# A change to a kernel

A Trainium2 kernel in Tile. Each change is traced through the code before it is run; then its result is given, and at the end why.

## The inputs

From the reference program:

~~~python
kernel_name = 'mk_decoder_preln_d2_seqx_r4_4db693'
~~~

The reference program's inputs, by name, type and shape:

~~~text
x: float32 [8, 256, 256]
ctx_2048: float32 [8, 256, 512]
itok_Bx1_68_817: int32 [8, 1]
L0_attn_Wq: float32 [256, 256]
L0_attn_bq: float32 [256]
L0_attn_Wk: float32 [256, 256]
L0_attn_bk: float32 [256]
L0_attn_Wv: float32 [256, 256]
L0_attn_bv: float32 [256]
L0_attn_Wo: float32 [256, 256]
L0_attn_bo: float32 [256]
L0_xattn_b: float32 [256]
L0_ffn_gate_w: float32 [256, 8]
L0_ffn_experts: float32 [8, 256, 256]
L1_attn_Wq: float32 [256, 256]
L1_attn_Wk: float32 [256, 256]
L1_attn_Wv: float32 [256, 256]
L1_attn_Wo: float32 [256, 256]
L1_xattn_Wq: float32 [256, 1024]
L1_xattn_Wkv: float32 [512, 2048]
L1_xattn_null_kv: float32 [2, 64]
L1_xattn_Wout: float32 [1024, 256]
L1_xattn_ln_scale: float32 [256]
L1_xattn_ln_bias: float32 [256]
L1_ffn_router_DE: float32 [256, 8]
L1_ffn_w1_eDF: float32 [8, 256, 704]
L1_ffn_w3_eDF: float32 [8, 256, 704]
L1_ffn_w2_eFD: float32 [8, 704, 256]
L1_ffn_ws1_DF: float32 [256, 704]
L1_ffn_ws3_DF: float32 [256, 704]
L1_ffn_ws2_FD: float32 [704, 256]
~~~

## The kernel

This version passes the check below. Parts that the changes do not touch are left out, as marked.

~~~python
import math
from contextlib import ExitStack
from functools import partial
import numpy as np
import concourse.bass as bass
import concourse.tile as tile
from concourse import mybir
from concourse._compat import with_exitstack
from concourse.masks import make_identity
F32 = mybir.dt.float32
BF16 = mybir.dt.bfloat16
I32 = mybir.dt.int32
# ... lines 13 to 18 left out
P = 128
B, S, D = 8, 256, 256
NT = B * S // P
H, HD = 16, 16
HP = 32
CTX = 512
XH, XD = 16, 64
E = 8
TOP = S // E
FF = 704
FCH = [(i, min(P, FF - i)) for i in range(0, FF, P)]
NFC = len(FCH)
SLOTS = NT + E - 1
FIRST = 2 * FF
TILES = NT + E // 2
# ... lines 34 to 40 stand in the diff
    keep = ctx.enter_context(tc.tile_pool(name="keep", bufs=1))
    dram = ctx.enter_context(tc.tile_pool(name="dram", bufs=1, space=DRAM))
    odd_i, filled_i, rare_i = (keep.tile([P, 1], I32, name=n) for n in ("odd_i", "filled_i", "rare_i"))
    pos_i = keep.tile([P, NT], I32, name="pos_i")
    exp_i = keep.tile([P, PAIRED + 2 * (TILES - PAIRED)], I32, name="exp_i")
    xs = dram.tile([TILES * P, D], F32, name="xs")
    packs = dram.tile([E, P, 2 * FIRST + NFC * D], F32, name="packs")
    yo = dram.tile([(TILES - COMMON + 1) * P, D], F32, name="yo")
    stored = plain(tc, a, out, dram, odd_i, filled_i, rare_i, pos_i, exp_i, xs, packs, yo)
# ... lines 50 to 60 left out
    one = ctx.enter_context(tc.tile_pool(name="o1", bufs=1))
    work = ctx.enter_context(tc.tile_pool(name="o2", bufs=2))
    mm = ctx.enter_context(tc.tile_pool(name="omm", bufs=2, space=PSUM))
# ... lines 64 to 126 left out
):
# ... lines 128 to 136 left out
    def weights(name, f, queue):
        w = wa.tile([P, 2, f], F32, name=name)
        if queue is not None:
# ... lines 140 to 179 left out
        to = packs[e, :, : 2 * FIRST].rearrange("p (c f) -> p c f", c=2)
# ... lines 181 to 184 left out
        to, w2 = packs[e, :, 2 * FIRST :].rearrange("p (c d) -> p c d", d=D), a["L1_ffn_w2_eFD"][e]
        nc.sync.dma_start(to[:, :full, :], w2[: full * P].rearrange("(c p) d -> p c d", p=P))
        nc.sync.dma_start(to[:tail, full, :], w2[full * P :])
    def norm_stats(views, eps, pool, tag):
# ... lines 189 to 191 left out
        for i, v in enumerate(views):
# ... lines 193 to 201 left out
    def layernorm_T(b, work, mm, bufs=2):
        xn = work.tile([P, 2, D], F32, tag="xn", name="xn", bufs=bufs)
        mv, rs = norm_stats([x[:, 2 * b + t, :] for t in range(2)], 1e-5, small, "ln")
        for t in range(2):
            last = normed(xn[:, t, :], x[:, 2 * b + t, :], mv, rs, t)
        return last, transposed(xn, work, mm, "xnT", bufs=bufs)
# ... lines 208 to 212 left out
    def transposed(rows, work, mm, tag, dst=None, bufs=2):
        ps = mm.tile([P, 2, 2 * P], F32, tag="mm", name="tr")
        for t in range(2):
            for c in range(2):
                nc.tensor.transpose(ps[:, c, t * P : (t + 1) * P], rows[:, t, c * P : (c + 1) * P], ident)
        if dst is None:
            dst = work.tile([P, 2, 2 * P], F32, tag=tag, name=tag, bufs=bufs)
        nc.scalar.copy(dst, ps)
        return dst
# ... lines 222 to 233 left out
    class Core:
# ... lines 235 to 241 left out
        def scores(self, step):
            c, kt, q0 = self.queries(step)
            n = S - q0
            st = scp.tile([P, 4, 2, S], F32, tag="sc", name="st")
            for r in range(4):
                rows = slice(HP * r, HP * r + HP)
                nc.tensor.matmul(
                    st[:, r, :, :n],
                    self.kT[rows, c, bass.ts(kt, P)],
                    self.qm[rows, :, c, q0:],
                    start=True,
                    stop=True,
                )
            pTs = []
            for k in range(2):
                pT = work.tile([P, 2, 2, S], F32, tag="pT", name="pT", bufs=4)
                kb = {} if self.bias is None else {"bias": self.bias[:, kt : kt + 1]}
                nc.scalar.activation(
                    pT[:, :, :, :n], st[:, 2 * k : 2 * k + 2, :, :n], AF.Exp, scale=self.scale, **kb
                )
                if self.causal:
                    nc.gpsimd.affine_select(
                        out=pT[:, :, :, :P],
                        in_=pT[:, :, :, :P],
                        compare_op=ALU.is_ge,
                        fill=0.0,
                        base=0,
                        pattern=[[0, 2], [0, 2], [1, P]],
                        channel_multiplier=-1,
                    )
                pTs.append(pT)
            self.exps[step] = pTs
        def values(self, step):
            c, kt, q0 = self.queries(step)
            if kt == 0:
                self.o, self.begun = op.tile([P, 2, S], F32, tag="o", name="o"), {}
            o, pTs = self.o, self.exps.pop(step)
            for m in range(2):
                for j in range(4):
# ... lines 281 to 288 left out
                    if kt == 0 and m == 0:
                        self.begun[j] = made
                    else:
                        tc.add_manual_dep(
                            made.ins, self.begun[j].ins.name, after, reason="it clears the bank's marks"
# ... lines 294 to 296 left out
    after = mybir.DependencyInfo(mybir.DependencyClass.NoSync, mybir.DependencyReason.DATA)
# ... lines 298 to 311 left out
    def rotary(qk, t, layer, work):
# ... lines 313 to 320 left out
        if layer == 0:
# ... lines 322 to 336 left out
    class SelfAttention:
        def __init__(self, b, layer, w, wo, bias, v_pad):
            self.b, self.layer, self.w, self.wo, self.bias, self.v_pad = b, layer, w, wo, bias, v_pad
        def load(self):
            if self.layer == 0 and self.b > 1:
                load_x(self.b)
            if self.layer == 1:
                pack(self.b)
        def stats(self):
            self.mv, self.rs = norm_stats([x[:, 2 * self.b + t, :] for t in range(2)], 1e-5, small, "ln")
        def norm(self):
            self.xn = work.tile([P, 2, D], F32, tag="xn", name="xn")
            for t in range(2):
                self.head = normed(self.xn[:, t, :], x[:, 2 * self.b + t, :], self.mv, self.rs, t)
        def rows(self):
            self.xnT = transposed(self.xn, work, mm, "xnT")
            self.qkr = work.tile([P, 2, 2 * D], F32, tag="qkr", name="qkr")
        def projected(self, ps, t, lo, hi):
            for c in range(2):
                product(ps, self.xnT[:, c, bass.ts(t, P)], self.w[:, c, lo:hi], c == 0, c == 1)
        def heads(self, t):
            qk = mm.tile([P, 2 * D], F32, tag="mm", name="qk")
            self.projected(qk, t, 0, 2 * D)
            qc, qs = rotary(qk, t, self.layer, work)
            if self.bias is not None:
                nc.gpsimd.tensor_tensor(qc, qc, self.bias[0][:, t, :], ALU.add)
            if not t:
                nc.gpsimd.tensor_tensor(self.qkr[:, t, :], qc, qs, ALU.add)
            self.parts = qc, qs
        def joined(self):
            nc.vector.tensor_tensor(self.qkr[:, 1, :], *self.parts, ALU.add)
        def vals(self, t):
            v = mm.tile([P, 2 * D], F32, tag="mm", name="v")
            self.projected(v[:, :D], t, 2 * D, 3 * D)
            put_values(nc.scalar.copy, self.v_pad, t, v[:, :D])
        def begin(self):
            kT = transposed(self.qkr[:, :, D:], work, mm, "kT")
            qps = mm.tile([P, 2, S], F32, tag="mm", name="qps")
            for t in range(2):
                for c in range(2):
                    nc.tensor.transpose(qps[:, c, bass.ts(t, P)], self.qkr[:, t, bass.ts(c, P)], ident)
            qm = masked_queries(work, qps, mask2)
            mine = dens[:, 2 * self.layer, 2 * self.b : 2 * self.b + 2]
            self.core = Core(kT, qm, self.v_pad, 1.0 / math.sqrt(HD), self.layer == 1, None, mine)
        def biased(self):
            if self.bias is not None:
# ... lines 383 to 385 left out
        def out(self, t):
            b, attT = self.b, self.core.attT
            xt = x[:, 2 * b + t, :]
            ps = mm.tile([P, 2 * D], F32, tag="mm", name="ao")[:, :D]
# ... lines 390 to 413 left out
    class CrossAttention:
        def __init__(self, b, v_pad):
            self.b, self.v_pad = b, v_pad
        def load(self):
            self.kT = work.tile([P, 2, S], F32, tag="memk", name="memk")
            nc.sync.dma_start(self.kT, a["ctx_T"][self.b, :D].rearrange("(c p) t -> p c t", p=P))
            self.mem = work.tile([P, 2, D], F32, tag="memv", name="memv")
            nc.sync.dma_start(self.mem, a["ctx_2048"][self.b, :, D:].rearrange("(t p) f -> p t f", p=P))
        def vals(self):
            for t in range(2):
                put_values(nc.gpsimd.tensor_copy, self.v_pad, t, self.mem[:, t, :])
        def stats(self):
            self.mv, self.rs = norm_stats([x[:, 2 * self.b + t, :] for t in range(2)], 1e-5, small, "ln")
        def norm(self):
            self.xn = work.tile([P, 2, D], F32, tag="xn", name="xnx")
            for t in range(2):
                normed(self.xn[:, t, :], x[:, 2 * self.b + t, :], self.mv, self.rs, t)
        def begin(self):
            b = self.b
            qps = mm.tile([P, 2, S], F32, tag="mm", name="qpsx")
            for t in range(2):
                for c in range(2):
                    nc.tensor.transpose(qps[:, c, bass.ts(t, P)], self.xn[:, t, bass.ts(c, P)], ident)
            qm = masked_queries(work, qps, mask2a[:, b, :])
            mine = dens[:, 1, 2 * b : 2 * b + 2]
            self.core = Core(self.kT, qm, self.v_pad, HD**-0.5, False, kbias[:, b, :], mine)
        def out(self):
            b = self.b
            ps = mm.tile([P, 2, D], F32, tag="mm", name="oR")
            for t in range(2):
                for c in range(2):
                    nc.tensor.transpose(ps[:, t, bass.ts(c, P)], self.core.attT[:, c, bass.ts(t, P)], ident)
# ... lines 446 to 449 left out
    padv = [padded_values(pads, f"padv{i}", engine) for i, engine in enumerate((nc.vector, nc.gpsimd))]
    work = first.enter_context(tc.tile_pool(name="aw", bufs=2))
    banks = ExitStack()
    mm = banks.enter_context(tc.tile_pool(name="amm", bufs=3, space=PSUM))
# ... lines 454 to 457 left out
    def turn():
        for t in range(2):
            qc, qs = rotary(bs[:, :2, :].rearrange("p i d -> p (i d)"), t, 0, work)
            nc.vector.tensor_tensor(turned[:, t, :], qc, qs, ALU.add)
    def add_up():
        ps = mm.tile([P, 2 * D], F32, tag="mm", name="ps")[:, :D]
# ... lines 464 to 469 left out
    one = w_exp.enter_context(tc.tile_pool(name="b1", bufs=1, side="right"))
    bwork = w_exp.enter_context(tc.tile_pool(name="b2", bufs=2, side="right"))
# ... lines 472 to 475 left out
    def expert_tables():
        nc.sync.dma_start(gate, a["L0_ffn_gate_w"].rearrange("(c p) e -> p c e", p=P))
        nc.gpsimd.dma_start(experts, a["L0_ffn_experts"].rearrange("e (c p) f -> p e c f", p=P))
        zero = one.tile([P, D], F32, name="zero")
        nc.gpsimd.memset(zero, 0.0)
        nc.gpsimd.dma_start(xs.rearrange("(s p) d -> p s d", p=P), zero.unsqueeze(1).to_broadcast([P, TILES, D]))
        nc.gpsimd.dma_start(
            ye[COMMON * P :].rearrange("(s p) d -> p s d", p=P), zero.unsqueeze(1).to_broadcast([P, TILES - COMMON, D])
        )
# ... lines 485 to 495 stand in the diff
            nc.tensor.transpose(kps[:, h, :P], key[:, bass.ts(h, P)], ident)
        nc.vector.tensor_copy(keycol, kps[:, :, 0])
        for h in range(2):
            nc.vector.tensor_scalar(later[:, h, :], key, keycol[:, h : h + 1], None, ALU.is_gt)
        num_i = one.tile([P, S], I32, name="num_i")
        nc.gpsimd.iota(num_i, [[1, S]], base=0, channel_multiplier=0)
        nc.vector.tensor_copy(num, num_i)
    def chosen_experts(b0, nb):
        xn = bwork.tile([P, 2 * nb, D], F32, tag="xnb", name="xnb")
        g = bwork.tile([P, nb, 2, E], F32, tag="g", name="g")
        for b in range(nb):
            mv, rs = norm_stats([x[:, 2 * (b0 + b) + t, :] for t in range(2)], 1e-5, small, "ln")
            yield
# ... lines 509 to 517 stand in the diff
                    product(lg[:, t, :E], xnT[:, c, bass.ts(t, P)], gate[:, c, :], c == 0, c == 1)
            nc.vector.tensor_scalar(g[:, b], lg[:, :, :E], 1e-6, None, ALU.max)
            yield
        gt = bwork.tile([P, 2, nb, E], F32, tag="gt", name="gt")
        for it in range(8):
            cs = mm.tile([P, nb, E], F32, tag="mm", name="cs")
            for t in range(2):
                product(cs, ones, g[:, :, t, :], t == 0, t == 1)
            rc = bwork.tile([P, nb, E], F32, tag="rc", name="rc")
            nc.vector.reciprocal(rc, cs)
            nc.vector.tensor_tensor(g, g, rc.unsqueeze(2).to_broadcast([P, nb, 2, E]), ALU.mult)
            rsum = bwork.tile([P, nb, 2], F32, tag="rsum", name="rsum")
            nc.vector.tensor_reduce(rsum, g, AX.X, ALU.add)
            rr = bwork.tile([P, nb, 2], F32, tag="rr", name="rr")
# ... lines 532 to 535 left out
        vps = mm.tile([nb * E, S], F32, tag="mm", name="vps")
        for t in range(2):
            nc.tensor.transpose(vps[:, bass.ts(t, P)], gt[:, t].rearrange("p b e -> p (b e)"), ident)
        v = bwork.tile([nb * E, S], F32, tag="v", name="v")
        nc.scalar.copy(v, vps)
        top = bwork.tile([nb * E, 2, TOP], F32, tag="top", name="top")
        place = bwork.tile([nb * E, TOP], U32, tag="place", name="place")
# ... lines 543 to 551 left out
        idx_row = bwork.tile([P, nb, S], F32, tag="idx_row", name="idx_row")
# ... lines 553 to 555 left out
        by_half = bwork.tile([2 * nb, 2, P], F32, tag="by_half", name="by_half")
        nc.sync.dma_start(by_half, slots.rearrange("k (q s) -> q k s", s=P))
        yield
        cps = mm.tile([P, 2, 2 * nb], F32, tag="mm", name="cps")
        for k in range(2):
            nc.tensor.transpose(cps[:, k, :], by_half[:, k, :], ident[: 2 * nb, : 2 * nb])
        col = bwork.tile([P, 2, 2 * nb], F32, tag="col", name="col")
        nc.vector.tensor_copy(col, cps)
        over = bwork.tile([P, 2 * nb], F32, tag="over", name="over")
        weight = bwork.tile([P, 2 * nb], F32, tag="weight", name="weight")
        apart = mybir.DependencyInfo(mybir.DependencyClass.Sync, mybir.DependencyReason.DATA)
        picks = []
        def picked(b):
            pick = bwork.tile([P, 2, S], F32, tag="pick", name="pick")
            for t in range(2):
                nc.gpsimd.tensor_scalar(pick[:, t, :], idx_row[:, b, :], tokid[:, t : t + 1], None, ALU.is_equal)
            picks.append(pick)
        picked(0)
        yield
        for b in range(nb):
            pick, put = picks[b], bwork.tile([P, 2, S], F32, tag="put", name="put")
            rps = mm.tile([P, 2, S], F32, tag="mm", name="rps")
            for c in range(2):
                for t in range(2):
                    product(rps[:, c, :], xn[:, 2 * b + t, bass.ts(c, P)], pick[:, t, :], t == 0, t == 1)
            rT = bwork.tile([P, 2, S], F32, tag="rT", name="rT")
            rows_made = nc.scalar.copy(rT, rps)
            yield
            y = mm.tile([P, 2, D], F32, tag="mm", name="y")
            for e in range(E):
                rows = slice(TOP * (e % 4), TOP * (e % 4) + TOP)
                for c in range(2):
                    nc.tensor.matmul(
                        y[rows, e // 4, :],
# ... lines 590 to 594 left out
            for h in range(2):
                q = 2 * b + h
                junk = bwork.tile([P, S], F32, tag="junk", name="junk")
# ... lines 598 to 613 left out
            ys = bwork.tile([P, 2, D], F32, tag="ys", name="ys")
# ... lines 615 to 620 left out
            back = mm.tile([P, 2, D], F32, tag="mm", name="back")
# ... lines 622 to 627 left out
    units = []
    for b in range(0, B, 2):
        for i in range(2):
            units.append(SelfAttention(b + i, 0, wqkv0, wo0, (turned, offset), padv[i]))
        for i in range(2):
            units.append(CrossAttention(b + i, padv[i]))
    wqkv1, wo1 = weights("l1_wqkv", 3 * D, None), weights("l1_wo", D, None)
    sin1 = const.tile([P, 2, HD], F32, name="sin1")
    for b in range(B):
        units.append(SelfAttention(b, 1, wqkv1, wo1, None, padv[b % 2]))
    nc8 = XH // 2
    def weights_x():
        w_exp.close()
        wd = ctx.enter_context(tc.tile_pool(name="wd", bufs=1, side="right"))
        wproj = ExitStack()
        ctxs = wproj.enter_context(tc.tile_pool(name="ctxs", bufs=1, side="right"))
        wp = wproj.enter_context(tc.tile_pool(name="wp", bufs=1, side="right"))
        wkv_x = wp.tile([P, CTX // P, 2 * XH * XD], F32, name="wkv_x")
        wq_x = wp.tile([P, 2, XH * XD], F32, name="wq_x")
        wout_x = wd.tile([P, XH * XD // P, D], F32, name="wout_x")
        nc.gpsimd.dma_start(wkv_x, a["L1_xattn_Wkv"].rearrange("(c p) f -> p c f", p=P))
        nc.gpsimd.dma_start(wq_x, a["L1_xattn_Wq"].rearrange("(c p) f -> p c f", p=P))
        nc.gpsimd.dma_start(wout_x, a["L1_xattn_Wout"].rearrange("(c p) f -> p c f", p=P))
        nkv = a["L1_xattn_null_kv"]
        nkrow = wd.tile([P, XD], F32, name="nkrow")
        nc.sync.dma_start(nkrow, nkv[0:1, :].to_broadcast([P, XD]))
        nvcol = wd.tile([P, 1], F32, name="nvcol")
        for g in range(2):
            nc.sync.dma_start(nvcol[XD * g : XD * (g + 1), :], nkv[1:2, :].rearrange("o d -> d o"))
        lns = wd.tile([P, D], F32, name="lns")
        nc.sync.dma_start(lns, a["L1_xattn_ln_scale"].rearrange("(o d) -> o d", o=1).to_broadcast([P, D]))
        lnb = wd.tile([P, D], F32, name="lnb")
        nc.sync.dma_start(lnb, a["L1_xattn_ln_bias"].rearrange("(o d) -> o d", o=1).to_broadcast([P, D]))
        return wd, ctxs, wproj, wkv_x, wq_x, wout_x, nkrow, nvcol, lns, lnb
    def tables_x(wd, wq_x, wout_x, nkrow, nvcol):
        wn = wd.tile([P, 2, 2, XD], F32, name="wn")
        nc.gpsimd.memset(wn, 0.0)
        for k in range(2):
            byk = work.tile([P, XH, XD], F32, tag="pT", name="byk", bufs=4)
            nc.vector.tensor_tensor(
                byk,
                wq_x[:, k, :].rearrange("p (h d) -> p h d", d=XD),
                nkrow.unsqueeze(1).to_broadcast([P, XH, XD]),
                ALU.mult,
            )
            for i in range(2):
                nc.vector.tensor_reduce(
                    wn[:, k, :, HP * i : HP * i + nc8 // 2],
                    byk.rearrange("p (c i g) d -> p i g c d", i=2, g=2)[:, i],
                    AX.X,
                    ALU.add,
                )
        own = wd.tile([P, 2], F32, name="own")
        nc.vector.tensor_reduce(own, ident.rearrange("p (g w) -> p g w", g=2), AX.X, ALU.add)
        nc.vector.tensor_tensor(own, own, nvcol.to_broadcast([P, 2]), ALU.mult)
        nvs = work.tile([P, nc8, P], F32, tag="pT", name="nvs", bufs=4)
        nc.gpsimd.memset(nvs, 0.0)
        for c in range(nc8):
            at = HP * (c % 2) + c // 2
            nc.vector.tensor_copy(nvs[:, c, at : at + XD + 1 : XD], own)
        nvw = wd.tile([P, D], F32, name="nvw")
        ps = mm.tile([P, 2, S], F32, tag="mm", name="nvw")
        for c in range(nc8):
            nc.tensor.matmul(ps[:, 0, :], nvs[:, c, :], wout_x[:, c, :], start=c == 0, stop=c == nc8 - 1)
        nc.vector.tensor_copy(nvw, ps[:, 0, :])
        hot = wd.tile([P, nc8, HP], F32, name="hot8")
        nc.gpsimd.memset(hot, 0.0)
        for i in range(2):
            nc.gpsimd.memset(hot.rearrange("p c w -> p (c w)")[:, HP * i : nc8 * HP : 2 * HP + 1], 1.0)
        return wn, nvw, hot
    plan = {}
    def beside(n, k, at, *made):
        plan.setdefault((n, k), []).append((at, made))
    def run(n, k, early):
        for at, made in sorted(plan.get((n, k), ()), key=lambda p: p[0]):
            if (at == EARLY) == early:
                for one_made in made:
                    one_made()
# ... lines 706 to 720 stand in the diff
        else:
            beside(n - 1, 0, 80, u.stats, u.vals)
            beside(n - 1, 1, EARLY, u.norm)
# ... lines 724 to 743 stand in the diff
        for n, k, at in (pieces, pieces, sooner, soonest)[i]:
            beside(4 * i + 4 + n, k, at, partial(next, made, None))
    for u in units[:2]:
        u.stats()
        u.norm()
# ... lines 749 to 769 stand in the diff
        if n == 2:
            nc.sync.dma_start(wqkv1, a["l1_wqkv"].rearrange("(c p) f -> p c f", p=P))
            nc.sync.dma_start(wo1, a["l1_wo"].rearrange("(c p) f -> p c f", p=P))
            nc.sync.dma_start(sin1, a["sin_halves"].rearrange("(t p) d -> p t d", p=P))
        if n + 2 < len(units):
            units[n + 2].load()
        for k in range(4):
            if k < 3:
                u.core.scores(k + 1)
            elif n + 1 < len(units):
                units[n + 1].core.scores(0)
            run(n, k, True)
            u.core.values(k)
            run(n, k, False)
            if (n, k) == (20, 1):
                for left in ex:
# ... lines 786 to 795 stand in the diff
    mm = banks.enter_context(tc.tile_pool(name="xmm", bufs=3, space=PSUM))
    scp = banks.enter_context(tc.tile_pool(name="xsc", bufs=2, space=PSUM))
    op = banks.enter_context(tc.tile_pool(name="xo", bufs=1, space=PSUM))
    fit = const.tile([P, B + 3], F32, name="fit")
    w_l0.close()
    full, tail = FF // P, FF % P
    def w_in(pool, src1, src3, name):
        t = pool.tile([P, 2, 2 * FF + tail], F32, name=name, tag=name)
        nc.sync.dma_start(t[:, :, :FF], src1.rearrange("(c p) f -> p c f", p=P))
# ... lines 805 to 819 left out
    def load_router():
        router = pool_s.tile([P, 2, E], F32, name="router")
        nc.gpsimd.dma_start(router, a["L1_ffn_router_DE"].rearrange("(c p) e -> p c e", p=P))
        shared.update(router=router, xnT=pool_s.tile([P, 2, B * S], F32, name="xnTe"))
# ... lines 824 to 838 left out
    def hidden_shared(q, pair, silu):
        def first(h, lo):
            for c in range(2):
                nc.tensor.matmul(
                    h, shared["ws13"][:, c, lo : lo + P], shared["xnT"][:, c, bass.ts(q, 2 * S)], start=c == 0, stop=c == 1
# ... lines 844 to 851 left out
    def hidden_seven(q, of_w, sx, mm, pair, spare):
        mid, xnT, lo = shared["mid_s"][q % 2], shared["xnT"], 2 * S * q
        def block(i, j):
            return xnT[:, j, lo + i * S : lo + (i + 1) * S]
# ... lines 856 to 861 left out
        def chunks(first, n):
# ... lines 863 to 868 left out
            def product_of(which, bank, fresh):
                for k in range(n):
# ... lines 871 to 878 left out
                    for other in (xb, yb):
                        for ins in read[id(other)] if other is not bank else ():
                            tc.declare_no_dep(made.ins, ins.ins, reason="another bank")
            product_of(1, xb, True)
            read[id(xb)].append(nc.scalar.copy(p1, xb))
            yield
            zb = mm.tile([P, 2 * S], F32, tag="mm", name="hz")[:, : n * S]
# ... lines 886 to 890 left out
            read[id(yb)].append(nc.scalar.copy(p5, yb))
            yield
            product_of(6, xb, False)
            read[id(xb)].append(nc.scalar.copy(u, xb))
            yield
            product_of(7, xb, False)
            read[id(xb)].append(nc.vector.tensor_tensor(p5, p5, xb, ALU.add))
            yield
            product_of(3, yb, False)
            read[id(yb)].append(nc.vector.tensor_tensor(u, u, yb, ALU.add))
# ... lines 901 to 905 left out
        def end(c):
            nc.tensor.matmul(
                ht, shared["ws13"][:, c, full * P : FF + tail], xnT[:, c, lo : lo + 2 * S], start=c == 0, stop=c == 1
# ... lines 909 to 925 left out
        ht = mm.tile([P, 2 * S], F32, tag="mm", name="ht")
# ... lines 927 to 935 left out
    def routed_norm(b, work):
        xn = work.tile([P, 2, D], F32, tag="y", name="xne", bufs=1)
# ... lines 938 to 940 left out
        for t in range(2):
            normed(xn[:, t, :], x[:, 2 * b + t, :], mv, rs, t)
        return xn
    def routed_rows(b, xn, work):
        transposed(xn, work, mm, "", shared["xnT"][:, :, bass.ts(b, S)])
    def routed_scores(b):
        ps = mm.tile([P, 2, D], F32, tag="mm", name="sc")
        for t in range(2):
            for c in range(2):
                product(
                    ps[:, t, :E], shared["xnT"][:, c, bass.ts(2 * b + t, P)], shared["router"][:, c, :], c == 0, c == 1
# ... lines 952 to 1000 left out
        nc.vector.tensor_copy(route["before"].rearrange("p j e -> p (j e)"), counts[:, n : 2 * n])
        nc.vector.tensor_scalar(route["odd"], counts[:, 2 * n :], P - 0.5, None, ALU.is_lt)
    def null_cross_attention(phase):
# ... lines 1004 to 1006 left out
        def features(dst, w, rows, copy):
            n = w.shape[1]
            for c2 in range(0, nc8, 2):
                ps = mm.tile([P, 2, S], F32, tag="mm", name="fm")
                for i in range(2):
                    for cc in range(n):
                        product(
                            ps[:, i, :], w[:, cc, (c2 + i) * P : (c2 + i + 1) * P], rows[:, cc, :], cc == 0, cc == n - 1
# ... lines 1015 to 1034 left out
        q_blocks = w_blocks(wq_x, 1, wsum.tile([P, 3, *shape], F32, name="twq"))
# ... lines 1036 to 1044 left out
        def sums_of_rows(rows, n, name, apart):
            def block(i, j):
                return rows[:, n * j : n * (j + 1), bass.ts(i, P)]
# ... lines 1048 to 1055 left out
        def seven(name, s_terms, t_terms, dst, tokens_first):
# ... lines 1057 to 1060 left out
            def reads(bank, ins):
                read[id(bank)].append(ins)
                return ins
            def product_of(which, bank, fresh):
                s, t = s_terms[which - 1], t_terms[which - 1]
                for i in range(1 if tokens_first else 4):
                    for c in range(n):
# ... lines 1068 to 1071 left out
                        for made in product(*args, fresh and i == 0 and c == 0, c == n - 1):
                            for other in (xb, yb):
                                for ins in read[id(other)] if other is not bank else ():
# ... lines 1075 to 1092 left out
            zb = mm.tile([P, 2 * S], F32, tag="mm", name=f"{name}z")
# ... lines 1094 to 1110 left out
        def vals(v, ctxT):
            for t in range(2):
                for hh in range(0, XH, 8):
                    ps = mm.tile([P, 8, XD], F32, tag="mm", name="vps")
# ... lines 1115 to 1124 left out
        def null_key(xnT):
            nps = mm.tile([P, 2, S], F32, tag="mm", name="nps")
            for k in range(2):
                product(nps[:, 0, :], wn[:, k].rearrange("p g w -> p (g w)"), xnT[:, k, :], k == 0, k == 1)
# ... lines 1129 to 1131 left out
        def weighted(kT, v, qT):
            def exp_scores(c):
                st = scp.tile([P, 2, 2, S], F32, tag="sc", name="stx")
                for kt in range(2):
                    for g in range(2):
                        rows = slice(XD * g, XD * (g + 1))
                        nc.tensor.matmul(
                            st[:, g, kt, :], kT[rows, c, bass.ts(kt, P)], qT[rows, c, :], start=True, stop=True
# ... lines 1140 to 1147 left out
            def sums(c, both):
                for g in range(2):
                    at = XD * g + HP * (c % 2)
                    nc.tensor.matmul(
                        den[at : at + HP, :],
                        hot8[:, c, :],
# ... lines 1154 to 1161 left out
            for c2 in range(0, nc8, 2):
# ... lines 1163 to 1165 left out
                for i, both in enumerate(before):
                    sums(c2 - 2 + i, both)
                o = mm.tile([P, 2, S], F32, tag="mm", name="ox")
                for i, (pT, _) in enumerate(now):
# ... lines 1170 to 1181 left out
            def rest():
                for i, both in enumerate(before):
# ... lines 1184 to 1222 left out
        def outward(b, oT, en):
            y = work.tile([P, 2, D], F32, tag="y", name="yx", bufs=1)
            ps = mm.tile([P, 2, D], F32, tag="mm", name="wo")
            for t in range(2):
                cols = bass.ts(t, P)
                product(ps[:, t, :], en[:, cols], nvw, True, False)
                for c in range(nc8):
                    product(ps[:, t, :], oT[:, c, cols], wout_x[:, c, :], False, c == nc8 - 1)
# ... lines 1231 to 1246 left out
        _, xnT = layernorm_T(0, work, mm, 1)
# ... lines 1248 to 1251 left out
        vals(v, ctxT)
        en = null_key(xnT)
        features(qT, wq_x, xnT, nc.vector.tensor_copy)
# ... lines 1255 to 1258 left out
        for b in range(B):
# ... lines 1260 to 1263 left out
            if more:
                _, xnT = layernorm_T(b + 1, work, mm, 1)
# ... lines 1266 to 1268 left out
            else:
# ... lines 1270 to 1275 left out
                order.enter_context(tc.manual_schedule(engines={mybir.EngineType.PE}))
            if more:
                order.enter_context(tc.manual_schedule(engines={mybir.EngineType.PE}))
            if b:
                routed_rows(b - 1, xe, work)
            if more:
                of_x = sums_of_rows(xnT, 1, "swq", True)
# ... lines 1283 to 1306 left out
            if more:
# ... lines 1308 to 1311 left out
                en = null_key(xnT)
# ... lines 1313 to 1316 left out
        with tc.manual_schedule(engines={mybir.EngineType.PE, mybir.EngineType.DVE}):
            for i, _ in enumerate(quarter(1)):
                if i == 0:
                    xn = routed_norm(B - 1, work)
                if i == 1:
                    routed_rows(B - 1, xn, work)
# ... lines 1323 to 1329 left out
    def token_experts(phase):
        one = phase.enter_context(tc.tile_pool(name="e1", bufs=1))
        work = phase.enter_context(tc.tile_pool(name="e2", bufs=2))
        wts = phase.enter_context(tc.tile_pool(name="e3", bufs=4))
        mm = phase.enter_context(tc.tile_pool(name="emm", bufs=4, space=PSUM))
# ... lines 1335 to 1342 left out
            ps = mm.tile([P, 2 * D], F32, tag="mm", name="out")[:, :D]
# ... lines 1344 to 1350 left out
        def joined(q, mid, i):
# ... lines 1352 to 1360 left out
        order.enter_context(tc.manual_schedule(engines={mybir.EngineType.PE, mybir.EngineType.DVE}))
# ... lines 1362 to 1383 left out
        joined(0, mids[0], 0)
# ... lines 1385 to 1390 left out
        begin = one.tile([P, 2, E], F32, name="begin")
        nc.vector.tensor_scalar(begin[:, 0, :], full_at[:, :E], 2.0, None, ALU.mult)
        nc.vector.tensor_tensor(begin[:, 1, :], all_at[:, :E], full_at[:, :E], ALU.subtract)
        nc.vector.tensor_scalar(begin[:, 1, :], begin[:, 1, :], filled[:, 0:1], None, ALU.add)
        far = one.tile([P, E], F32, name="far")
        nc.vector.tensor_tensor(far, begin[:, 1, :], begin[:, 0, :], ALU.subtract)
        nc.vector.scalar_tensor_tensor(far, pairs, -2.0, far, ALU.mult, ALU.add)
        gated(1)
        joined(0, mids[0], 1)
# ... lines 1400 to 1402 left out
        nc.vector.tensor_tensor(place, rank_in, route["before"], ALU.add)
        nc.vector.scalar_tensor_tensor(left, each(pairs), float(P), place, ALU.mult, ALU.is_le)
        nc.vector.tensor_tensor(left, left, each(far), ALU.mult)
        nc.vector.tensor_tensor(left, left, each(begin[:, 0, :]), ALU.add)
# ... lines 1407 to 1411 left out
        def put_rows(j):
# ... lines 1413 to 1418 left out
            for other in puts:
                tc.declare_no_dep(put.ins, other.ins, reason="other rows")
            puts.append(put)
        gated(2)
        joined(0, mids[0], 2)
# ... lines 1424 to 1427 left out
        for k in range(2):
            nc.vector.tensor_tensor(
                past[:, :, k, :],
                tcol.unsqueeze(2).to_broadcast([P, n_at, E - 1]),
                begin[:, k, 1:].unsqueeze(1).to_broadcast([P, n_at, E - 1]),
# ... lines 1433 to 1439 left out
        joined(0, mids[0], 3)
# ... lines 1441 to 1446 left out
        mids.append(mid_s[0])
        for i, _ in enumerate(hidden_shared(2, pair, silu)):
# ... lines 1449 to 1451 left out
        for i in range(4):
            joined(1, mids[1], i)
        for i in range(3):
            joined(2, mids[2], i)
        order.close()
        def rows(t):
            xr = work.tile([P, D], F32, tag="xr", name="xr", bufs=4)
            get = nc.gpsimd.dma_start(xr, xs[bass.ts(t, P), :])
            for put in puts:
                tc.add_manual_dep(get.ins, put.ins.name, landed, reason="a tile's rows come from any token")
            return xr
        def first_weights(t):
            sets = []
            for i in [t] if t < PAIRED else [2 * t - PAIRED, 2 * t - PAIRED + 1]:
# ... lines 1466 to 1469 left out
                sets.append((w13, of))
            return sets
        def second_weights(sets):
            for i, (w13, of) in enumerate(sets):
# ... lines 1474 to 1476 left out
        def turned(tiles):
            ps = mm.tile([P, 2, 2 * P], F32, tag="mm", name="xrp")
            n = P * len(tiles)
            for i, xr in enumerate(tiles):
# ... lines 1481 to 1485 left out
        def into(sets, xrT):
            mid_r.append(mid_r.pop(0))
            mid, n = mid_r[-1], P // len(sets)
            def first(h, lo):
                for i, (w13, _) in enumerate(sets):
# ... lines 1491 to 1495 left out
        def outof(t, mid, sets):
            ps = mm.tile([P, 2 * D], F32, tag="mm", name="out")[:, :D]
            for i in range(NFC):
                for k, h in enumerate((slice(0, 64), slice(64, P))):
# ... lines 1500 to 1510 left out
        def slots(order, beside):
            n = len(order)
            xr = [rows(t) for t in order[:2]]
# ... lines 1514 to 1516 left out
            beside()
            xr = [rows(t) for t in order[2:4]]
            ahead = into(sets[0], xrT[0])
            for i, t in enumerate(order):
                now = ahead
                if i + 2 < n:
                    sets.append(first_weights(order[i + 2]))
                if i + 1 < n:
                    second_weights(sets[i + 1])
                if i + 2 < n and i % 2 == 0:
                    xrT += turned(xr)
                    xr = [rows(t) for t in order[i + 4 : i + 6]]
# ... lines 1529 to 1531 left out
        with tc.manual_schedule(engines={mybir.EngineType.PE, mybir.EngineType.SP}):
            slots(
                [0, 1, 12, 2, 3, 13, 4, 5, 14, 6, 7, 15, 8, 9, 16, 10, 11], lambda: joined(2, mids[2], 3)
            )
        ov = out.rearrange("b (t p) d -> (b t) p d", p=P)
        with tc.manual_schedule(engines={mybir.EngineType.PE}):
# ... lines 1538 to 1547 left out
        with tc.issue_after(last.ins), tc.manual_schedule(engines={mybir.EngineType.DVE}):
            for i in range(4):
# ... lines 1550 to 1552 left out
                if i:
                    lo = group[0]
                    stored.append(nc.sync.dma_start(ov[lo : lo + 4].rearrange("t p d -> p t d"), x[:, lo : lo + 4, :]))
                joined(3, mid, i)
                stored.append(nc.sync.dma_start(ov[12 + i], x[:, 12 + i, :]))
# ... lines 1558 to 1563 left out
def general(ctx: ExitStack, tc: tile.TileContext, a: dict, out: bass.AP):
# ... lines 1565 to 1573 left out
    wd = w_l1.enter_context(tc.tile_pool(name="wd", bufs=1))
    wq_x = wd.tile([P, 2, XH * XD], F32, name="wq_x")
    wkv_x = wd.tile([P, CTX // P, 2 * XH * XD], F32, name="wkv_x")
    wout_x = wd.tile([P, XH * XD // P, D], F32, name="wout_x")
    w_l0 = ExitStack()
    wa = w_l0.enter_context(tc.tile_pool(name="wa", bufs=1))
    def attention_weights(layer, bias):
# ... lines 1581 to 1650 left out
    def layernorm_T(b, work, mm):
        xn = work.tile([P, 2, D], F32, tag="xn", name="xn")
# ... lines 1653 to 1656 left out
    def transposed(rows, work, mm, tag, dst=None):
        ps = mm.tile([P, 2, 2 * P], F32, tag="mm", name="tr")
        for t in range(2):
            for c in range(2):
                nc.tensor.transpose(ps[:, c, t * P : (t + 1) * P], rows[:, t, c * P : (c + 1) * P], ident)
        if dst is None:
            dst = work.tile([P, 2, 2 * P], F32, tag=tag, name=tag)
        nc.scalar.copy(dst, ps)
        return dst
# ... lines 1666 to 1674 left out
        ps = ps_pool.tile([P, 4, P], F32, tag="mm", name="hT")
# ... lines 1676 to 1679 left out
    def attention(pad, shift, v_aug, scale, causal, pools):
        work, mm, smp, stp, op = pools
# ... lines 1682 to 1714 left out
        def scores(h):
            c, rows = h // 4, slice(HP * (h % 4), HP * (h % 4) + shift + 1)
            st = stp.tile([P, 2 * S], F32, tag="st", name="st")
            pT = work.tile([P, 2 * S], F32, tag="pT", name="pT", bufs=4)
            nc.tensor.matmul(st[:, :S], kT[rows, c, :P], qT[rows, c, :], start=True, stop=not causal)
            if causal:
                nc.tensor.matmul(st[:, :P], identb, mask_kq, start=False, stop=True)
            nc.tensor.matmul(st[:, S:n], kT[rows, c, P:], qT[rows, c, q0:], start=True, stop=not causal)
            if causal:
                nc.tensor.matmul(st[:, S:n], identb, mask_kq, start=False, stop=True)
            nc.scalar.activation(pT[:, :n], st[:, :n], AF.Exp, scale=scale)
            return pT
# ... lines 1727 to 1749 left out
    def self_attention(b, layer, w, wo, bias, pad, pools):
        work, mm = pools[:2]
        _, xnT = layernorm_T(b, work, mm)
# ... lines 1753 to 1763 left out
            qk = mm.tile([P, 2 * D], F32, tag="mm", name="qk")
            projected(qk, 0, 2 * D)
            v = mm.tile([P, 2 * D], F32, tag="mm", name="v")
# ... lines 1767 to 1798 left out
            ps = mm.tile([P, 2 * D], F32, tag="mm", name="ao")[:, :D]
# ... lines 1800 to 1818 left out
    def cross_attention(b, pad, pools):
        work, mm = pools[:2]
# ... lines 1821 to 1825 left out
        for t in range(2):
            heads = mem[:, t, :].rearrange("p (s h d) -> p s h d", s=2, d=HD)
# ... lines 1828 to 1860 left out
    def chosen_experts(phase):
        one = phase.enter_context(tc.tile_pool(name="b1", bufs=1))
        work = phase.enter_context(tc.tile_pool(name="b2", bufs=2))
        mm = phase.enter_context(tc.tile_pool(name="bmm", bufs=2, space=PSUM))
# ... lines 1865 to 1867 left out
        xn = one.tile([P, NT, D], F32, name="xnb")
        lg = sums.tile([P, NT, E], F32, tag="sum", name="lg")
        for b in range(B):
# ... lines 1871 to 1873 left out
            xnT = transposed(xn[:, 2 * b : 2 * b + 2, :], work, mm, "xnT")
# ... lines 1875 to 1923 left out
        key = one.tile([P, S], F32, name="key")
        nc.vector.tensor_copy(key, key_i.rearrange("p e r -> p (e r)"))
        kps = mm.tile([P, 2, 2 * P], F32, tag="mm", name="kps")
# ... lines 1927 to 1953 left out
        for b in range(B):
# ... lines 1955 to 1959 left out
            rps = mm.tile([P, 2, S], F32, tag="mm", name="rps")
# ... lines 1961 to 1968 left out
            for e in range(E):
                rows = slice(TOP * (e % 4), TOP * (e % 4) + TOP)
# ... lines 1971 to 1996 left out
    def null_cross_attention(phase):
        one = phase.enter_context(tc.tile_pool(name="d1", bufs=1))
        work = phase.enter_context(tc.tile_pool(name="d2", bufs=2))
        mm = phase.enter_context(tc.tile_pool(name="dmm", bufs=2, space=PSUM))
# ... lines 2001 to 2044 left out
        for b in range(B):
# ... lines 2046 to 2054 left out
                    ps = mm.tile([P, 2, S], F32, tag="mm", name="fm")
# ... lines 2056 to 2071 left out
                    ps = mm.tile([P, 8, XD], F32, tag="mm", name="vps")
# ... lines 2073 to 2082 left out
            _, xnT = layernorm_T(b, work, mm)
            features(qT, qTb, wq_x, xnT, nc.vector.tensor_copy)
            shift = shifts[b % 2]
            for t in range(2):
                cols = bass.ts(t, P)
                ns = mm.tile([P, 2 * S], F32, tag="mm", name="ns")[:, :XH]
# ... lines 2089 to 2091 left out
                for g in range(2):
                    rows = slice(XD * g, XD * (g + 1))
# ... lines 2094 to 2102 left out
            tps = mm.tile([P, 4 * S], BF16, tag="mm", name="tps")
# ... lines 2104 to 2108 left out
            nps = mm.tile([P, 2 * S], F32, tag="mm", name="nps")[:, :S]
# ... lines 2110 to 2115 left out
            def exp_scores(c):
                pTs = []
                for g in range(2):
                    rows = slice(XD * g, XD * (g + 1))
# ... lines 2120 to 2156 left out
                ops = mm.tile([P, 2 * S], F32, tag="mm", name="ops")[:, :S]
# ... lines 2158 to 2162 left out
                ps = mm.tile([P, 2 * D], F32, tag="mm", name="wo")[:, :D]
# ... lines 2164 to 2176 left out
    def token_experts(phase):
        one = phase.enter_context(tc.tile_pool(name="e1", bufs=1))
        work = phase.enter_context(tc.tile_pool(name="e2", bufs=2))
        wts = phase.enter_context(tc.tile_pool(name="e3", bufs=2))
        mm = phase.enter_context(tc.tile_pool(name="emm", bufs=2, space=PSUM))
# ... lines 2182 to 2198 left out
        xn = one.tile([P, NT, D], F32, name="xne")
        xnT = one.tile([P, 2, B * S], F32, name="xnTe")
# ... lines 2201 to 2236 left out
        count, before = counts[:, 0], counts[:, 1]
# ... lines 2238 to 2256 left out
        rows = one.tile([P, E], F32, name="rowse")
# ... lines 2258 to 2300 left out
            ps = mm.tile([P, 2 * D], F32, tag="mm", name="out")[:, :D]
# ... lines 2302 to 2319 left out
            ps = mm.tile([P, 2, 2 * P], F32, tag="mm", name="xrp")
# ... lines 2321 to 2370 left out
~~~

## The check

Each version is built for the chip and then run in the instruction-level simulator with its race detector on. The run must end, and the outputs must be finite and agree with the reference within bounds. A version can fail by a data race, a semaphore race, a deadlock, NaN or inf, wrong values, a read of memory that it has not written, or a refusal by the build. The simulator fills memory that was never written with NaN and refuses most reads of bytes that still belong to an earlier tile. Tile gives a tile its slot at its first write; tiles of one tag take their slots in the order in which the code first writes them, while other ready work may be reordered; a deadlock over slots is found when the kernel is built.

## Change 1, to the kernel above

~~~diff
--- before.py
+++ after.py
@@ -34,7 +34,7 @@
 COMMON = NT + 1
 PAIRED = NT - E // 2
 NEG = -1.0e30
-PINNED = {mybir.EngineType.PE, mybir.EngineType.DVE, mybir.EngineType.Activation}
+PINNED = {mybir.EngineType.PE, mybir.EngineType.DVE, mybir.EngineType.Activation, mybir.EngineType.Pool}
 @with_exitstack
 def decoder(ctx: ExitStack, tc: tile.TileContext, a: dict, out: bass.AP):
     nc = tc.nc
@@ -485,11 +485,12 @@
         nc.gpsimd.dma_start(yo.rearrange("(s p) d -> p s d", p=P), zero.unsqueeze(1).to_broadcast([P, TILES - COMMON + 1, D]))
         for e in range(E):
             nc.gpsimd.dma_start(packs[e, FF % P :, 2 * FIRST + FF // P * D :], zero[FF % P :])
-    def slot_tables():
+    key = one.tile([P, S], F32, name="key")
+    def slot_keys():
         key_i = one.tile([P, E, TOP], I32, name="key_i")
         nc.gpsimd.iota(key_i, [[1, E], [E, TOP]], base=0, channel_multiplier=0)
-        key = one.tile([P, S], F32, name="key")
         nc.vector.tensor_copy(key, key_i.rearrange("p e r -> p (e r)"))
+    def slot_tables():
         kps = mm.tile([P, 2, 2 * P], F32, tag="mm", name="kps")
         keycol = one.tile([P, 2], F32, name="keycol")
         for h in range(2):
@@ -509,9 +510,11 @@
             for t in range(2):
                 normed(xn[:, 2 * b + t, :], x[:, 2 * (b0 + b) + t, :], mv, rs, t)
             yield
+        xnTs = []
         for b in range(nb):
-            xnT = transposed(xn[:, 2 * b : 2 * b + 2, :], bwork, mm, "xnbT")
+            xnTs.append(transposed(xn[:, 2 * b : 2 * b + 2, :], bwork, mm, "xnbT"))
             yield
+        for b, xnT in enumerate(xnTs):
             lg = mm.tile([P, 2, D], F32, tag="mm", name="lg")
             for t in range(2):
                 for c in range(2):
@@ -706,15 +709,22 @@
     EARLY = 0
     for n, u in enumerate(units):
         if u.__class__ is SelfAttention:
-            beside(n - 2, 1, 80, u.stats)
-            beside(n - 2, 2, EARLY, u.norm)
+            if n == 22:
+                beside(20, 1, 80, u.stats)
+                beside(20, 2, EARLY, u.norm)
+            elif n % 4 == 0 and u.layer == 0:
+                beside(n - 3, 2, 80, u.stats)
+                beside(n - 3, 3, EARLY, u.norm)
+            else:
+                beside(n - 2, 0, 80, u.stats)
+                beside(n - 2, 1, EARLY, u.norm)
             beside(n - 2, 2, 30, u.rows)
             beside(n - 2, 3, 30, partial(u.heads, 0))
             beside(n - 1, 0, 30, partial(u.heads, 1))
-            beside(n - 1, 1, 20, u.joined)
-            beside(n - 1, 1, 30, partial(u.vals, 0))
+            beside(n - 1, 1, EARLY, u.joined)
+            beside(n - 1, *((2, 30) if u.layer == 0 and n % 4 else (1, 30)), partial(u.vals, 0))
             beside(n - 1, 1, 60, u.begin)
-            beside(*((n, 0, 40) if u.layer else (n - 1, 2, 30) if n % 4 else (n - 1, 3, 40)), partial(u.vals, 1))
+            beside(*((n, 0, 40) if u.layer else (n - 1, 2, 31) if n % 4 else (n - 1, 3, 40)), partial(u.vals, 1))
             beside(n, 3, 80, u.biased)
             for t in range(2):
                 beside(n + 1, *((2 + t, 40) if u.layer else (0, 20 + t)), partial(u.out, t))
@@ -724,20 +734,25 @@
             beside(n - 1, 1, 60, u.begin)
             beside(n + 1, *((2, 40) if n % 4 == 2 else (0, 20)), u.out)
     beside(0, 2, 40, add_up)
-    beside(3, 3, 50, slot_tables)
-    begun = (-1, 3, 80), (0, 0, EARLY), (0, 0, 80), (0, 1, EARLY)
-    pieces = begun + (
-        (0, 3, 40), (1, 0, 70), (1, 2, 40), (1, 3, 40),
-        (2, 0, 70), (2, 1, 45), (2, 2, 10), (2, 2, 70), (2, 3, 70), (3, 0, 70), (3, 1, 45), (3, 2, 70),
-        (3, 3, 10), (4, 0, EARLY), (4, 0, 85), (4, 1, EARLY),
-        (4, 2, 70), (4, 3, 10), (5, 1, 10), (5, 2, 15), (5, 3, 10), (6, 1, 10), (6, 2, 15),
+    beside(2, 2, 85, slot_keys)
+    beside(3, 2, 50, slot_tables)
+    begun = (-1, 2, 80), (0, 0, EARLY), (0, 0, 80)
+    start = begun + (
+        (0, 2, EARLY), (0, 3, 40), (0, 3, 41), (1, 0, 70), (1, 2, 70),
+        (1, 3, 70), (2, 0, 70), (2, 1, 45), (2, 2, 10), (2, 2, 70), (2, 3, 70), (3, 0, 70), (3, 1, 45),
+        (3, 2, 70), (3, 3, 85),
     )
-    sooner = pieces[:-6] + ((4, 3, 35), (5, 0, 50), (5, 1, 35), (5, 2, 50), (5, 3, 50), (6, 0, 50))
+    pieces = start + (
+        (4, 0, 85), (4, 2, EARLY), (4, 3, 70), (5, 1, 10), (5, 2, 10), (5, 3, 10), (5, 3, 20), (6, 1, 10), (6, 2, 15),
+    )
+    sooner = start + (
+        (4, 0, 85), (4, 1, 85), (4, 3, 20), (5, 0, 50), (5, 1, 35), (5, 2, 20), (5, 2, 50), (5, 3, 50), (6, 0, 50),
+    )
     soonest = begun + (
-        (0, 1, 65), (0, 2, 35), (0, 2, 50), (0, 3, 50),
-        (1, 0, 45), (1, 1, 10), (1, 1, 70), (1, 2, 70), (1, 3, 35), (1, 3, 70), (2, 0, 35), (2, 0, 70),
-        (2, 1, 10), (2, 2, EARLY), (2, 2, 85), (2, 3, EARLY),
-        (3, 0, 70), (3, 1, 10), (3, 2, 35), (3, 3, 35), (3, 3, 50), (4, 0, 50), (4, 1, 10),
+        (0, 1, EARLY), (0, 1, 65), (0, 1, 66), (0, 2, 50), (0, 2, 51),
+        (0, 3, 60), (1, 0, 45), (1, 1, 10), (1, 1, 70), (1, 2, 70), (1, 3, 35), (1, 3, 70), (2, 0, 35),
+        (2, 0, 70), (2, 1, 85), (2, 2, EARLY), (2, 2, 85),
+        (3, 0, 10), (3, 0, 50), (3, 1, 35), (3, 2, 35), (3, 2, 50), (3, 3, 35), (4, 0, 50),
     )
     ex = [chosen_experts(2 * i, 2) for i in range(B // 2)]
     for i, made in enumerate(ex):
@@ -749,21 +764,23 @@
         if u is units[0]:
             opening = ExitStack()
             opening.enter_context(tc.issue_after(u.head.ins))
-            turn()
             order = ExitStack()
             order.enter_context(tc.manual_schedule(engines=PINNED))
-        u.rows()
-        u.heads(0)
-        if u is units[0]:
+            turn()
+            u.rows()
+            u.heads(0)
             u.vals(0)
             u.heads(1)
             u.joined()
             u.vals(1)
             for v in units[:2]:
                 v.load()
+        else:
+            units[0].begin()
+            units[0].core.scores(0)
+            u.rows()
+            u.heads(0)
             key_tables()
-            u.begin()
-            u.core.scores(0)
     for n, u in enumerate(units):
         if n == 1:
             expert_tables()
@@ -786,10 +803,10 @@
                     assert next(left, None) is None
                 wd, ctxs, wproj, wkv_x, wq_x, wout_x, nkrow, nvcol, lns, lnb = weights_x()
         opening.close()
-    wn, nvw, hot8 = tables_x(wd, wq_x, wout_x, nkrow, nvcol)
     order.close()
     for t in range(2):
         units[-1].out(t)
+    wn, nvw, hot8 = tables_x(wd, wq_x, wout_x, nkrow, nvcol)
     first.close()
     banks.close()
     banks = ExitStack()
~~~

### Trace

**1. The diff, in order.**
- `PINNED` gains `EngineType.Pool`: Pool keeps program order.
- `key` is made outside its function. `slot_keys` writes `key_i` and `key`, and `slot_tables` keeps the `kps`, `keycol`, `later` and `num` part.
- `chosen_experts`: both `transposed(...)` calls (tag `xnbT`, PSUM tag `mm`) come before the two `lg` blocks.
- Plan of `SelfAttention`: `stats` and `norm` move to three different places. `joined` goes EARLY, and `vals` moves for some units.
- `slot_keys` at (2,2,85), `slot_tables` at (3,2,50), new lists `start`, `pieces`, `sooner`, `soonest`.
- Opening: order of `turn`, `rows`, `heads`, `begin` and `key_tables`.
- `tables_x` moves behind `order.close()` and the last `out` calls.

**2. Pool pinned.** Can a pinned Pool wait for a slot that only later work frees? With the pinned engines in program order, this needs a tile of a tag first written before the last reader of the tile `bufs` places earlier. Tag `xn` has two slots. Around unit 4 the printed steps are:
- unit 4 `norm` at (1,3,EARLY), read by `rows` at (2,2,30);
- unit 5 `norm` at (3,1,EARLY), read at (3,2,30).

The cross units' own `norm` step is in left-out lines, but their `begin` is at (n-1,1,60), so unit 3 reads its `xn` at (2,1,60). Two are live at most if that norm sits near its begin. No cycle appears in the printed lines.

**3. Tables.** Who writes `key` before `slot_tables` reads it? `nc.vector.tensor_copy(key, key_i...)` at (2,2,85) precedes (3,2,50), and Tile adds the dependency. The first `next` of expert set 0 comes at (3,2,80), later still. This closes.

**4. `xnbT`.** Two tiles are live before the first `lg`, in `bwork` with `bufs=2` and `nb=2`. Set i+1 transposes at its (0,3), set i has read its tiles by (1,2), four units earlier. PSUM tag `mm` holds no tile across these yields, because `transposed` copies out at once. This closes.

**5. Number of `next` calls.** The old lists had 4+4+8+4+7 = 27 entries. The new counts:
- `start`: 3+5+8+2 = 18;
- `pieces`: 18+9 = 27;
- `sooner`: 18+9 = 27;
- `soonest`: 3+5+8+4+7 = 27.

The generator has the same eight yields in its first part: four from norms, two from transposes, two from gates. The last set ends at unit 16+4 = 20, k = 0, ahead of the assertion at (20,1).

**6. Data behind the expert sets.** Set 0 starts at (3,2,80) with `x` of batch 0. Unit 2 writes that by `out` at (3,2,40). Batch 1 is read at (4,0,80), and unit 3's `out` is at (4,0,20). At the other end, set 2 ends at (18,0,50) and unit 20 takes `stats` at (18,0,80). Set 3 ends at (20,0,50) and unit 22 is held to (20,1,80) by the special case. These orders hold in the trace.

**7. `stats` of layer 0.** The rule now reads `elif n % 4 == 0 and u.layer == 0: beside(n - 3, 2, 80, u.stats)`, then `beside(n - 3, 3, EARLY, u.norm)`. Is `x` of that batch in SBUF by then? The units are SA0, SA1, CA0, CA1, SA2, and so on. Unit 4 is therefore `SelfAttention(2, 0, ...)`. Its `stats` reads `x[:, 2 * self.b + t, :]`, that is `x[:, 4]` and `x[:, 5]`, at (1,2,80).

Who writes those bytes? `load` holds `if self.layer == 0 and self.b > 1: load_x(self.b)`. The loop calls it by `if n + 2 < len(units): units[n + 2].load()`. By hand:
- n = 0 loads unit 2, a cross unit that brings `memk` and `memv`;
- n = 1 loads unit 3, a cross unit as well;
- n = 1, k = 2 runs unit 4's `stats`;
- n = 1, k = 3, EARLY runs unit 4's `norm` on the same columns;
- n = 2 calls `units[4].load()`, hence `load_x(2)`.

The opening loads only `for v in units[:2]: v.load()`, batches 0 and 1, for which the `b > 1` test does nothing. The read is traced one whole unit before its DMA.

**8. Does something else save it?** The old place was (n-2,1,80), behind the load at the head of n-2, so the old rule was sound. Tile derives dependencies from the traced order: the `stats` read has no earlier writer of `x[:, 4:6]`, and `load_x(2)` becomes a write after a read, held back until the statistics and norm have finished. The pinned engines do not change this. The body of `load_x` and the first loads of `x` are left out, but the printed guard loads batches above 1 through `load`.

**9. Middle and last trips.** Unit 8 (batch 4): `stats` at (5,2,80), load at the head of n = 6. Unit 12 (batch 6): (9,2,80) against n = 10. Both have the same fault. Unit 5 (batch 3): `stats` at (3,0,80), load at the head of n = 3, sound. Unit 16 is layer 1 and takes the other branch.

**10. Opening and end.** Unit 0's `rows`, `heads`, `joined` and `vals` precede `begin`, and unit 1's `heads(1)`, `vals(0)` and `begin` stand at (0,0,30), (0,2,30) and (0,1,60). `joined` at (0,1,EARLY) follows `heads(1)` and precedes `begin`. `vals(1)` of unit 1 sits at (0,2,31), before `units[1].core.values(0)` in n = 1. `tables_x` still precedes `first.close()` and `banks.close()`, so `work` and `mm` are open, and `wout_x` and `nkrow` are loaded by `weights_x`. These close.

**11. Weighing.** The printed lines show no slot cycle and no refusal by the build. The fault of step 7 does not depend on the schedule: the statistics of batch 2 read SBUF columns that nothing has filled. The simulator puts NaN there, so NaN would follow if the read itself were let through. The read of never-written memory comes first, during unit 1. The forecast is a failure by that read, with NaN as the alternative name.

Verdict before the run: it reads memory that it has not written, or goes out of bounds (chance of passing: 8 in 100).

### Result

The version read memory that it had not written, or went out of bounds.

~~~text
RuntimeError: Attempt to read data for sbuf tensor x_74 (id: 11) accessed memory that's uninitialized
~~~

## Trying a fix

Step 7 found it and step 9 listed units 8 and 12. The message's `x_74` is the tile `x`, whose columns 4 and 5 unit 4 reads before `load_x(2)`; the id, 11, adds nothing. Both calls must follow `units[n + 2].load()`, so these three units take unit 22's offsets.

~~~diff
--- before.py
+++ after.py
@@ -714,6 +714,6 @@
                 beside(20, 2, EARLY, u.norm)
             elif n % 4 == 0 and u.layer == 0:
-                beside(n - 3, 2, 80, u.stats)
-                beside(n - 3, 3, EARLY, u.norm)
+                beside(n - 2, 1, 80, u.stats)
+                beside(n - 2, 2, EARLY, u.norm)
             else:
                 beside(n - 2, 0, 80, u.stats)
~~~

Unit 4 is loaded at the head of n = 2, takes `stats` at (2,1,80) and `norm` at (2,2,EARLY), before `rows` at (2,2,30). Units 8 and 12 follow alike. Unit 3 reads its `xn` at (2,1,60), so two slots suffice. No expert set has statistics open there. The remaining risk is a second fault in later units or in left-out lines, since the run stopped early. Chance of passing: 85 in 100.

The patched version passed the check.

The pass bears out that the early placements were the fault, though the message came from unit 4 alone and units 8 and 12 rest on the trace, and it shows that no second fault lay behind them in the simulator; the patched version was not run on a chip. The patch cures it: units 4, 8 and 12 now read `x` behind their load. It gives up the earlier `stats` and `norm` of those units, back at their old offsets. The `else` branch's (n-2,0,80) and (n-2,1,EARLY) also follow the load, but were not tried for these three units.

## Why change 1 failed

A read must follow, in traced order, the write that fills its bytes: Tile derives its dependencies from traced accesses, so a later DMA becomes a write after the read. Before the change, `stats` at (n-2,1,80) stood behind the load at the head of unit n-2. A chip would be harmed too (not run): no wait orders the read behind the load, so the norm uses whatever SBUF holds.

The trace in hindsight. The forecast was right, and by the right cause. Step 7 decided it, with step 8 ruling out a rescue by Tile.

Step 7's "one whole unit before its DMA" is false: the read is at the end of k = 2 of n = 1 and the load at the head of n = 2, so only the step k = 3 lies between.

Step 4's "four units earlier" is false: unit 4i+5 against 4i+8 is three. Its "set i+1 transposes at its (0,3)" fails for the last set, where `soonest` gives (0,1,65) and (0,1,66). The closure survives both.

Step 1's "move to three different places" is false for unit 22, which keeps its old (20,1,80) and (20,2,EARLY).

The counts of 27 in step 5 hold. Step 2's "The cross units' own `norm` step is in left-out lines" is false: the kernel prints `beside(n - 1, 1, EARLY, u.norm)` in the `else` branch. Unit 3's norm is thus at (2,1,EARLY), near its begin, and the count of two live `xn` tiles holds.

Step 8 rested on the left-out body of `load_x`. Change 1 reached the simulator, so its build had already settled the slot doubt under pinned Pool, and the patched version's pass does so for the offsets it uses.

To carry over. When a change moves a read to an earlier place in the traced order, find the call that loads those bytes and compare both places in traced order for each branch of the plan, because Tile makes a later load wait for the read rather than the read for the load.
